# Four-layer image network: attention, gated convolution, spatial and non-local attention

A Trainium2 kernel in Tile, and a series of changes to it. Each change is traced through the code, then its result is given.

`fast_path` processes four 64x64x64 images; `layer0`, `layer2` and `layer3` append work items, and the `conv` and `misc` lanes feed `layer1` and the projection generators in between. Each item runs `fn()`, ticks both lanes, runs the functions in `due`, and ticks the lanes again, so the declared microseconds fix where every lane step stands in the code. TensorE writes products into three `ps` and two `acc` PSUM slots; ScalarE and VectorE carry them into SBUF tiles of the tags `big`, `e`, `t` and `pad`. `tc.manual_schedule` keeps TensorE, ScalarE and VectorE in code order. The softmaxes use fixed shifts, and a range check at the end starts `general_path` if any sum leaves its bounds.

## The inputs

The reference program's inputs, by name, type and shape:

~~~text
x: float32 [4, 64, 64, 64]
L0_conv_Wq: float32 [64, 64]
L0_conv_bq: float32 [64]
L0_conv_Wk: float32 [64, 64]
L0_conv_bk: float32 [64]
L0_conv_Wv: float32 [64, 64]
L0_conv_bv: float32 [64]
L0_conv_gamma: float32 [1]
L1_conv_ln1_g: float32 [64]
L1_conv_ln1_b: float32 [64]
L1_conv_pw1_w: float32 [64, 256]
L1_conv_pw1_b: float32 [256]
L1_conv_dw_w: float32 [3, 3, 1, 256]
L1_conv_dw_b: float32 [256]
L1_conv_sca_w: float32 [128, 128]
L1_conv_sca_b: float32 [128]
L1_conv_pw2_w: float32 [128, 64]
L1_conv_pw2_b: float32 [64]
L1_conv_beta: float32 [1, 1, 1, 64]
L1_conv_ln2_g: float32 [64]
L1_conv_ln2_b: float32 [64]
L1_conv_pw3_w: float32 [64, 256]
L1_conv_pw3_b: float32 [256]
L1_conv_pw4_w: float32 [128, 64]
L1_conv_pw4_b: float32 [64]
L1_conv_gamma: float32 [1, 1, 1, 64]
L3_conv_g_W: float32 [64, 32]
L3_conv_g_b: float32 [32]
L3_conv_phi_W: float32 [64, 32]
L3_conv_phi_b: float32 [32]
L3_conv_theta_W: float32 [64, 32]
L3_conv_theta_b: float32 [32]
L3_conv_w_W: float32 [32, 64]
L3_conv_w_b: float32 [64]
L3_conv_gamma: float32 [64]
L3_conv_beta: float32 [64]
~~~

## The kernel

This version passes the check below. Parts that the changes do not touch are left out, as marked.

~~~python
from contextlib import ExitStack
import concourse.bass as bass
import concourse.tile as tile
from concourse import mybir
from concourse.masks import make_identity
from concourse._compat import with_exitstack
F32 = mybir.dt.float32
AF = mybir.ActivationFunctionType
ALU = mybir.AluOpType
AX = mybir.AxisListType
PSUM = bass.MemoryType.PSUM
@with_exitstack
def general_path(ctx: ExitStack, tc: tile.TileContext, a: dict, out: bass.AP):
    nc = tc.nc
    B, H, W, C = a["x"].shape
    N = H * W
    assert (B, H, W, C) == (4, 64, 64, 64)
    EPS1, EPS3 = 1e-6, 1e-3
    const = ctx.enter_context(tc.tile_pool(name="const", bufs=1))
    keep = ctx.enter_context(tc.tile_pool(name="keep", bufs=1))
    big = ctx.enter_context(tc.tile_pool(name="big", bufs=3))
    xp = ctx.enter_context(tc.tile_pool(name="xp", bufs=3))
    wk = ctx.enter_context(tc.tile_pool(name="wk", bufs=8))
    vp = ctx.enter_context(tc.tile_pool(name="vp", bufs=1))
    sm = ctx.enter_context(tc.tile_pool(name="sm", bufs=3))
    pp = ctx.enter_context(tc.tile_pool(name="pp", bufs=2, space=PSUM))
    pa = ctx.enter_context(tc.tile_pool(name="pa", bufs=2, space=PSUM))
    def new_ps():
        return pp.tile([128, 1024], F32, tag="ps", name="ps")
    def new_acc():
        return pa.tile([128, 1024], F32, tag="acc", name="acc")
    def new_wk():
        return wk.tile([128, 1024], F32, tag="wk", name="wk")
    def new_big():
        return big.tile([128, 66 * 66], F32, tag="big", name="big")
    def new_x():
        return xp.tile([128, 32 * 65], F32, tag="x", name="x")[:, 0:2048]
    def new_xp():
        t = xp.tile([128, 32 * 65], F32, tag="x", name="x")
        return t.rearrange("p (w h) -> p w h", h=65)
# ... lines 41 to 43 left out
    xr = keep.tile([128, 2, N], F32, name="xr")
    wy = keep.tile([128, 2, W, C], F32, name="wy")
# ... lines 46 to 50 left out
    ident = const.tile([128, 128], F32, name="ident")
    make_identity(nc, ident)
    jmat = const.tile([128, 128], F32, name="jmat")
# ... lines 54 to 56 left out
    cmat = const.tile([128, 128], F32, name="cmat")
    nc.vector.tensor_sub(cmat, ident, jmat)
    bnmat = const.tile([128, 128], F32, name="bnmat")
    nc.gpsimd.memset(bnmat, 1.0 / (B * N))
    ones = const.tile([128, 64], F32, name="ones")
    nc.gpsimd.memset(ones, 1.0)
    eps1 = const.tile([128, 1], F32, name="eps1")
    nc.gpsimd.memset(eps1, EPS1)
    eps3 = const.tile([128, 1], F32, name="eps3")
# ... lines 66 to 83 left out
    rows = const.tile([n_rows, 128], F32, name="rows")
# ... lines 85 to 97 left out
    vec = const.tile([128, n_rows], F32, name="vec")
# ... lines 99 to 104 left out
    def V(nm, i=0, lo=0, hi=128):
        k = col[nm] + i
        return vec[lo:hi, k : k + 1]
    gam0 = const.tile([128, 1], F32, name="gam0")
# ... lines 109 to 111 left out
    def bcast_rows(nm):
        n = a[nm].shape[0]
        t = const.tile([128, n], F32, name="bc_" + nm)
        nc.gpsimd.dma_start(
            out=t, in_=a[nm].rearrange("(o n) -> o n", o=1).to_broadcast([128, n])
        )
        return t
# ... lines 119 to 123 left out
    def load2(nm):
        n = a[nm].shape[1]
        t = const.tile([128, n], F32, name="w_" + nm)
        for d in range(2):
            nc.gpsimd.dma_start(out=t[64 * d : 64 * d + 64, :], in_=a[nm])
        return t
# ... lines 130 to 133 left out
    def doubled(nm):
        n = a[nm].shape[1]
        t = const.tile([128, 2, 64], F32, name="d_" + nm)
        if n < 64:
            nc.gpsimd.memset(t, 0.0)
        for d in range(2):
            for e in range(2):
                nc.gpsimd.dma_start(out=t[64 * d : 64 * d + 64, e, 0:n], in_=a[nm])
        return t.rearrange("p e n -> p (e n)")
# ... lines 143 to 146 left out
    sca = const.tile([128, 128], F32, name="sca")
    nc.gpsimd.dma_start(out=sca, in_=a["L1_conv_sca_w"])
    pw2 = const.tile([128, C], F32, name="pw2")
    nc.gpsimd.dma_start(out=pw2, in_=a["L1_conv_pw2_w"])
    pw4 = const.tile([128, C], F32, name="pw4")
    nc.gpsimd.dma_start(out=pw4, in_=a["L1_conv_pw4_w"])
    www = const.tile([128, 65], F32, name="www")
# ... lines 154 to 157 left out
    diag = const.tile([128, 9, 128], F32, name="diag")
    for k in range(9):
        nc.vector.tensor_scalar_mul(diag[:, k, :], ident, V("L1_conv_dw_w", 2 * k))
    pwb = const.tile([128, 2, 2], F32, name="pwb")
# ... lines 162 to 168 left out
    resb = const.tile([128, 2], F32, name="resb")
    nc.vector.tensor_mul(resb[:, 0:1], V("L1_conv_pw2_b"), V("L1_conv_beta"))
    nc.vector.tensor_mul(resb[:, 1:2], V("L1_conv_pw4_b"), V("L1_conv_gamma"))
    def load_x(bp):
        xs = [new_x(), new_x()]
        for g in range(4):
            ps = new_ps()
            for i in range(8):
                nc.tensor.transpose(
                    ps[:, bass.ts(i, 128)], xr[:, bp, bass.ts(8 * g + i, 128)], ident
                )
            v = ps.rearrange("p (i b h) -> p i b h", i=8, b=2)
            for i, copy in enumerate((nc.vector.tensor_copy, nc.scalar.copy)):
                dst = xs[i][:, bass.ts(g, 512)].rearrange("p (i h) -> p i h", h=H)
                copy(dst, v[:, :, i, :])
        return xs
    def tok(x, s, j):
        if len(x.shape) == 3:
            return x[64 * s : 64 * s + 64, bass.ts(j, 8), 0:64]
        return x[64 * s : 64 * s + 64, bass.ts(j, 512)]
    def layer0(x):
# ... lines 190 to 198 left out
        v = vp.tile([128, 32, C], F32, tag="v", name="v")
# ... lines 200 to 216 left out
        for t in range(33):
            now = None
            if t < 32:
                e = [new_wk() for _ in range(4)]
                nmx = sm.tile([128, 4], F32, tag="nmx", name="nmx")
                sums = sm.tile([128, 4], F32, tag="sums", name="sums")
                vq = sm.tile([128, 4, C], F32, tag="vq", name="vq")
# ... lines 224 to 248 left out
            if now:
                nm = sm.tile([128, 1], F32, tag="nm", name="nm")
                nc.vector.tensor_reduce(nm, nmx, AX.X, ALU.min)
                wr = sm.tile([128, 4], F32, tag="wr", name="wr")
                act(wr, nmx, AF.Exp, bias=nm, scale=-1.0)
                tot = sm.tile([128, 1], F32, tag="tot", name="tot")
                prod = sm.tile([128, 4], F32, tag="prod", name="prod")
                stt(prod, sums, 1.0, wr, ALU.mult, ALU.mult, accum_out=tot)
                rec = sm.tile([128, 1], F32, tag="rec", name="rec")
# ... lines 258 to 268 left out
    def norm(x, g):
        y = new_xp()
        for j in range(4):
            ps = new_ps()
            xs = x[:, bass.ts(j, 512)]
            mm(ps[:, 0:512], cmat, xs, start=True, stop=True)
            t = new_wk()
            act(t[:, 0:512], ps[:, 0:512], AF.Square)
            mm(ps[:, 512:1024], jmat, t[:, 0:512], start=True, stop=True)
            act(t[:, 512:1024], ps[:, 512:1024], AF.Sqrt, bias=eps1)
            nc.vector.reciprocal(t[:, 0:512], t[:, 512:1024])
            stt(
                y[:, bass.ts(j, 8), 0:64],
                ps[:, 0:512].rearrange("p (w h) -> p w h", h=H),
                g,
                t[:, 0:512].rearrange("p (w h) -> p w h", h=H),
                ALU.mult,
                ALU.mult,
            )
        return y
    def layer1(x):
# ... lines 290 to 316 left out
        ysum = sm.tile([128, 4], F32, tag="ysum", name="ysum")
# ... lines 318 to 347 left out
        ytot = sm.tile([128, 1], F32, tag="ytot", name="ytot")
# ... lines 349 to 351 left out
        ch = sm.tile([128, 1], F32, tag="ch", name="ch")
        nc.vector.tensor_scalar(ch, ps[:, 0:1], 1.0 / N, V("L1_conv_sca_b"), ALU.mult, ALU.add)
        pw2s = sm.tile([128, C], F32, tag="pw2s", name="pw2s")
# ... lines 355 to 397 left out
    def neg_max(nmr, lhs, rhs, chunks):
        mx = sm.tile([128, 8, 4], F32, tag="mx", name="mx")
# ... lines 400 to 405 left out
        nm = sm.tile([128, 8], F32, tag="nm8", name="nm8")
# ... lines 407 to 410 left out
    def layer2(x, b):
# ... lines 412 to 421 left out
        def maxima(ib):
            nmr = sm.tile([8, 128], F32, tag="nmr", name="nmr")
            neg_max(
                nmr,
                lambda r, ic: ko[0:64, bass.ts(ic, 128)],
                lambda r, jc: ko[0:64, bass.ts(jc, 512)],
                range(8 * ib, 8 * ib + 8),
            )
            nc.sync.dma_start(
                out=qm[64:65, bass.ts(ib, 1024)].rearrange("o (t n) -> o t n", t=8), in_=nmr
            )
# ... lines 433 to 480 left out
    def layer3(b):
# ... lines 482 to 502 left out
        gx = vp.tile([128, 32, 33], F32, tag="gx", name="gx")
# ... lines 504 to 519 left out
        def maxima(nb):
            nmr = sm.tile([8, 128], F32, tag="nmr", name="nmr")
# ... lines 522 to 534 left out
        for nb in range(4):
# ... lines 536 to 567 left out
            for r in range(2):
                rows_ = slice(64 * r, 64 * r + 33)
                nc.vector.tensor_copy(y[rows_, 0:512], acc[rows_, bass.ts(r, 512)])
            for r in range(2):
                rows_ = slice(64 * r, 64 * r + 33)
# ... lines 573 to 576 left out
                rec = sm.tile([128, 8], F32, tag="rec8", name="rec8")[p0 : p0 + 64, :]
# ... lines 578 to 583 left out
                )
    xs = None
    for b in range(B):
        if b % 2 == 0:
# ... lines 588 to 592 left out
    def channel_mean(src):
        ps = new_ps()
        for bp in range(2):
            part = sm.tile([128, C], F32, tag="part", name="part")
            nc.vector.tensor_reduce(part, src(bp).rearrange("p w c -> p c w"), AX.X, ALU.add)
            mm(ps[:, 0:C], bnmat, part, start=bp == 0, stop=bp == 1)
        return ps[:, 0:C]
    mean = const.tile([128, C], F32, name="mean")
    nc.vector.tensor_copy(mean, channel_mean(lambda bp: wy[:, bp]))
    def squares(bp):
        nc.vector.tensor_sub(wy[:, bp], wy[:, bp], mean.unsqueeze(1).to_broadcast([128, W, C]))
        t = new_big()[:, 0:N].rearrange("p (w c) -> p w c", c=C)
        act(t, wy[:, bp], AF.Square)
        return t
    scale = const.tile([128, C], F32, name="scale")
    act(scale, channel_mean(squares), AF.Sqrt, bias=eps3)
    nc.vector.reciprocal(scale, scale)
    nc.vector.tensor_mul(scale, scale, gam3)
    for bp in range(2):
        dst = out[2 * bp : 2 * bp + 2].rearrange("b h w c -> (b h) (w c)")
        for g in range(4):
# ... lines 614 to 616 left out
            nc.gpsimd.tensor_add(xv, xv, bet3.unsqueeze(1).to_broadcast([128, 16, C]))
            nc.vector.tensor_mul(wvv, wvv, scale.unsqueeze(1).to_broadcast([128, 16, C]))
            nc.vector.tensor_add(xv, xv, wvv)
            nc.sync.dma_start(out=dst[:, cols], in_=xr[:, bp, cols])
SHIFT0, SHIFT2 = -38.0, -80.0
LO, HI = 1e-26, 1e26
@with_exitstack
def fast_path(ctx: ExitStack, tc: tile.TileContext, a: dict, out: bass.AP, bad):
    nc = tc.nc
    B, H, W, C = a["x"].shape
    N = H * W
    assert (B, H, W, C) == (4, 64, 64, 64)
    EPS1, EPS3 = 1e-6, 1e-3
    const = ctx.enter_context(tc.tile_pool(name="const", bufs=1))
    keep = ctx.enter_context(tc.tile_pool(name="keep", bufs=1))
    big = ctx.enter_context(tc.tile_pool(name="big", bufs=5))
    ep = ctx.enter_context(tc.tile_pool(name="ep", bufs=6))
    tp = ctx.enter_context(tc.tile_pool(name="tp", bufs=2))
    xn = ctx.enter_context(tc.tile_pool(name="xn", bufs=1))
    sm = ctx.enter_context(tc.tile_pool(name="sm", bufs=2))
    pp = ctx.enter_context(tc.tile_pool(name="pp", bufs=3, space=PSUM))
    pa = ctx.enter_context(tc.tile_pool(name="pa", bufs=2, space=PSUM))
    PW = 65
    def new_ps(name="ps"):
        return pp.tile([128, 1024], F32, tag="ps", name=name)
    def new_acc(name="acc"):
        return pa.tile([128, 512], F32, tag="acc", name=name)
    def new_e(name="e"):
        return ep.tile([128, 2048], F32, tag="e", name=name)
    def new_t(name="t"):
        return tp.tile([128, 1024], F32, tag="t", name=name)
    def new_big(name):
        return big.tile([128, 4096], F32, tag="big", name=name)
    def new_pad(name="pad"):
        return big.tile([128, 66 * PW + 2], F32, tag="pad", name=name, bufs=1)
    mm = nc.tensor.matmul
    act = nc.scalar.activation
    stt = nc.vector.scalar_tensor_tensor
    X = keep.tile([128, B, 2048], F32, name="X")
    by_rows = "h (q p w) c -> p h q (w c)"
    rows_x = []
    for b in range(B):
        if b % 2 == 0:
            both = new_big("xr")
        t = both[:, bass.ts(b % 2, 2048)].rearrange("p (q n) -> p q n", n=128)
        src = a["x"][b].rearrange(by_rows, p=2, w=2)
        for g in range(2):
            for p in range(2):
                nc.sync.dma_start(
                    out=t[64 * p : 64 * p + 64, bass.ts(g, 8)], in_=src[p, :, bass.ts(g, 8)]
                )
        rows_x.append(t)
    ident = const.tile([128, 128], F32, name="ident")
    make_identity(nc, ident)
    cmat = const.tile([128, 128], F32, name="cmat")
    nc.gpsimd.memset(cmat, 0.0)
    sel = new_t("sel")[:, 0:128]
    nc.gpsimd.memset(sel, 0.0)
    for s in range(2):
        nc.gpsimd.memset(cmat[64 * s : 64 * s + 64, 64 * s : 64 * s + 64], -1.0 / C)
        nc.gpsimd.memset(sel[64 * s : 64 * s + 64, s:128:32], 1.0)
    nc.vector.tensor_add(cmat, cmat, ident)
    jsel = const.tile([128, 32], F32, name="jsel")
    nc.vector.tensor_scalar_mul(jsel, sel[:, 0:32], 1.0 / C)
    bsel = const.tile([128, 128], F32, name="bsel")
    ps = new_ps()
    nc.tensor.transpose(ps[:, 0:128], sel, ident)
    nc.vector.tensor_copy(bsel, ps[:, 0:128])
    eps1 = const.tile([128, 1], F32, name="eps1")
    nc.gpsimd.memset(eps1, EPS1)
    eps3 = const.tile([128, 1], F32, name="eps3")
    nc.gpsimd.memset(eps3, EPS3)
    ones = const.tile([128, 64], F32, name="ones")
    nc.gpsimd.memset(ones, 1.0)
    def blocks(nm, weight, n_out, places, width):
        t = const.tile([128, width], F32, name=nm)
        nc.gpsimd.memset(t, 0.0)
        for s, o in places:
            nc.gpsimd.dma_start(out=t[64 * s : 64 * s + 64, o : o + n_out], in_=a[weight])
        return t
# ... lines 697 to 727 left out
    vec = const.tile([128, n_rows], F32, name="vec")
# ... lines 729 to 731 left out
    def V(nm, i=0, lo=0, hi=128):
        k = col[nm] + i
        return vec[lo:hi, k : k + 1]
    gam0 = const.tile([128, 1], F32, name="gam0")
# ... lines 736 to 738 left out
    def bcast_rows(nm):
        n = a[nm].shape[0]
        t = const.tile([128, n], F32, name="bc_" + nm)
        nc.gpsimd.dma_start(
            out=t, in_=a[nm].rearrange("(o n) -> o n", o=1).to_broadcast([128, n])
        )
        return t
# ... lines 746 to 748 left out
    sca = const.tile([128, 128], F32, name="sca")
    nc.gpsimd.dma_start(out=sca, in_=a["L1_conv_sca_w"])
    pw2 = const.tile([128, C], F32, name="pw2")
    nc.gpsimd.dma_start(out=pw2, in_=a["L1_conv_pw2_w"])
    pw3 = blocks("pw3", "L1_conv_pw3_w", 256, [(0, 0), (1, 0)], 256)
    pw4 = const.tile([128, C], F32, name="pw4")
# ... lines 755 to 762 left out
    for jj in range(2):
        t = const.tile([128, 128], F32, name=f"wo{jj}")
# ... lines 765 to 769 left out
    pwb = const.tile([128, 2, 2], F32, name="pwb")
# ... lines 771 to 777 left out
    resb = const.tile([128, 2], F32, name="resb")
    nc.vector.tensor_mul(resb[:, 0:1], V("L1_conv_pw2_b"), V("L1_conv_beta"))
    nc.vector.tensor_mul(resb[:, 1:2], V("L1_conv_pw4_b"), V("L1_conv_gamma"))
    sums0 = const.tile([128, B, 32], F32, name="sums0")
    sums2 = const.tile([128, B, 32], F32, name="sums2")
    ext3 = const.tile([128, B, 2, 2], F32, name="ext3")
    bst = const.tile([128, B, 2, 2, 6], F32, name="bst")
    def load_x(b):
        for g in range(2):
            ps = new_ps()
            for i in range(8):
                nc.tensor.transpose(ps[:, bass.ts(i, 128)], rows_x[b][:, 8 * g + i, :], ident)
            (nc.vector.tensor_copy if g else nc.scalar.copy)(X[:, b, bass.ts(g, 1024)], ps)
            yield 3.0
    def tok(x, s, j):
        return x[64 * s : 64 * s + 64, bass.ts(j, 512)]
    items, due = [], {}
    def at(i, fn):
        due.setdefault(i, []).append(fn)
    class Lane:
        def __init__(self):
            self.now, self.next, self.gens = 0.0, 0.0, []
        def add(self, *gens):
            if not self.gens:
                self.next = self.now
            self.gens += gens
        def step(self):
            try:
                self.next = max(self.next, self.now - 8.0) + next(self.gens[0])
            except StopIteration:
                self.gens.pop(0)
        def tick(self, us):
            self.now += us
            while self.gens and self.next <= self.now:
                self.step()
        def drain(self):
            while self.gens:
                self.step()
    conv, misc = Lane(), Lane()
    class Image:
        pass
    im = [Image() for _ in range(B)]
    def project0(b):
        x, m = X[:, b], im[b]
        m.q, kv = new_big("q"), new_big("kv")
        m.k = kv[:, 0:2048]
        m.v = kv[:, 2048:4096].rearrange("p (t c) -> p t c", c=C)
        for j in range(4):
            ps = new_ps()
            for s in range(2):
                mm(
                    ps[:, bass.ts(s, 512)], wq[64 * s : 64 * s + 64, :], tok(x, s, j),
                    start=True, stop=True,
                )
            nc.vector.tensor_scalar_add(
                m.q[:, 0:N].rearrange("p (s n) -> p s n", s=2)[:, :, bass.ts(j, 512)],
                ps.rearrange("p (s n) -> p s n", s=2),
                V("L0_conv_bq"),
            )
            yield 3.0
        for j in range(2):
            ps = new_ps()
            for i in range(2):
                mm(ps[:, bass.ts(i, 512)], wk, x[:, bass.ts(2 * j + i, 512)], start=True, stop=True)
            act(m.k[:, bass.ts(j, 1024)], ps, AF.Identity, bias=V("L0_conv_bk"))
            yield 3.0
        for j in range(2):
            ps = new_ps()
            for i in range(8):
                mm(ps[:, bass.ts(i, 128)], x[:, bass.ts(8 * j + i, 128)], wv, start=True, stop=True)
            for s in range(2):
                nc.vector.tensor_add(
                    m.v[:, 16 * s + 8 * j : 16 * s + 8 * j + 8, :],
                    ps.rearrange("p (t s c) -> p t s c", s=2, c=C)[:, :, s, :],
                    bv.unsqueeze(1).to_broadcast([128, 8, C]),
                )
            yield 3.0
    def layer0(b):
        x, m, first = X[:, b], im[b], len(items)
        tiles = {}
        def scores(t):
            es = [new_e() for _ in range(2)]
            zs = sm.tile([128, 4], F32, tag="zs", name="zs", bufs=4)
            vq = sm.tile([128, C], F32, tag="vq", name="vq", bufs=4)
            for g in range(4):
                ps = new_ps()
                for r in range(2):
                    rows_ = slice(64 * r, 64 * r + 64)
                    mm(
                        ps[:, bass.ts(r, 512)], m.q[rows_, bass.ts(t, 128)],
                        m.k[rows_, bass.ts(g, 512)], start=True, stop=True,
                    )
                act(
                    es[g // 2][:, bass.ts(g % 2, 1024)], ps, AF.Exp, bias=SHIFT0,
                    accum_out=zs[:, g : g + 1],
                )
            tiles[t] = es, vq, zs
        def scale(t):
            es, vq, zs = tiles[t]
            tot = sums0[:, b, t : t + 1]
            nc.vector.tensor_reduce(tot, zs, AX.X, ALU.add)
            rec = sm.tile([128, 1], F32, tag="rec", name="rec")
            nc.vector.reciprocal(rec, tot)
            nc.vector.tensor_scalar_mul(vq, m.v[:, t, :], rec)
        def products(p, half):
            accs = [new_acc() for _ in range(2)]
            for t in (2 * p, 2 * p + 1):
                es, vq, _ = tiles[t]
                for g in range(2):
                    for r in range(2):
                        mm(
                            accs[g][64 * r : 64 * r + 64, :], vq,
                            es[half][:, 1024 * g + 512 * r : 1024 * g + 512 * r + 512],
                            start=t == 2 * p, stop=t == 2 * p + 1,
                        )
            for g in range(2):
                xs = x[:, bass.ts(2 * half + g, 512)]
                stt(xs, accs[g], gam0, xs, ALU.mult, ALU.add)
        for t in range(32):
            items.append((lambda t=t: scores(t), 3.6))
        for p in range(16):
            for half in range(2):
                at(first + 2 * p + 2 + half, lambda p=p, half=half: products(p, half))
        for t in range(32):
            at(first + t, lambda t=t: scale(t))
    def norm(x, g, y):
        var = None
        for jp in range(2):
            ps = new_ps()
            for i in range(2):
                mm(ps[:, bass.ts(i, 512)], cmat, x[:, bass.ts(2 * jp + i, 512)], start=True, stop=True)
            t = new_t()
            act(t, ps, AF.Square)
            nc.vector.tensor_copy(y[:, bass.ts(jp, 1024)], ps)
            yield 7.0
            if var is None:
                var = new_ps("var")
            for i in range(2):
                p = 32 * (2 * jp + i)
                mm(var[p : p + 32, 0:512], jsel, t[:, bass.ts(i, 512)], start=True, stop=True)
        t = new_t()
        act(t[:, 0:512], var[:, 0:512], AF.Sqrt, bias=eps1)
        nc.vector.reciprocal(t[:, 512:1024], t[:, 0:512])
        yield 10.0
        for jp in range(2):
            ps = new_ps()
            for i in range(2):
                p = 32 * (2 * jp + i)
                mm(
                    ps[:, bass.ts(i, 512)], bsel[p : p + 32, :], t[p : p + 32, 512:1024],
                    start=True, stop=True,
                )
            ys = y[:, bass.ts(jp, 1024)]
            stt(ys, ps, g, ys, ALU.mult, ALU.mult)
            yield 3.5
    def layer1(b):
        x = X[:, b]
        y = xn.tile([128, 2048], F32, tag="xn", name="xn")
        yield from norm(x, V("L1_conv_ln1_g"), y)
        yg = new_big("yg")[:, 0:N].rearrange("p (w h) -> p w h", h=H)
        ysum = sm.tile([128, 4], F32, tag="ysum", name="ysum")
        for r in (1, 0):
# ... lines 940 to 946 left out
            for j in range(4):
# ... lines 948 to 953 left out
                for s in range(2):
# ... lines 955 to 958 left out
                    )
                yield 3.5
            for j in range(4):
                w0 = 16 * j
                y2 = yg[:, w0 : w0 + 16, :]
                out_ = y2 if r else new_t("y1").rearrange("p (w h) -> p w h", h=H)
                for k in range(9):
                    o = (w0 + k % 3) * PW + k // 3
                    win = pad[:, o : o + 16 * PW].rearrange("p (w h) -> p w h", h=PW)[:, :, 0:H]
                    wt = V("L1_conv_dw_w", 2 * k + r)
                    if k == 0:
                        nc.vector.tensor_scalar(out_, win, wt, V("L1_conv_dw_b", r), ALU.mult, ALU.add)
                    else:
                        stt(out_, win, wt, out_, ALU.mult, ALU.add)
                    yield 1.8
                if not r:
                    stt(y2, out_, 1.0, y2, ALU.mult, ALU.mult, accum_out=ysum[:, j : j + 1])
                    yield 1.8
        ytot = sm.tile([128, 1], F32, tag="ytot", name="ytot")
        nc.vector.tensor_reduce(ytot, ysum, AX.X, ALU.add)
        yield 3.5
        ps = new_ps()
        mm(ps[:, 0:1], sca, ytot, start=True, stop=True)
        ch = sm.tile([128, 1], F32, tag="ch", name="ch")
        nc.vector.tensor_scalar(ch, ps[:, 0:1], 1.0 / N, V("L1_conv_sca_b"), ALU.mult, ALU.add)
        pw2s = sm.tile([128, C], F32, tag="pw2s", name="pw2s")
        nc.vector.tensor_scalar_mul(pw2s, pw2, ch)
        yield 3.5
        for j in range(4):
            ps = new_ps()
            for s in range(2):
# ... lines 990 to 993 left out
                )
            t = new_t()
            act(t[:, 0:512], ps[:, 0:512], AF.Identity, bias=resb[:, 0:1], scale=V("L1_conv_beta"))
            xs = x[:, bass.ts(j, 512)]
            nc.vector.tensor_add(xs, xs, t[:, 0:512])
            yield 3.5
        z = xn.tile([128, 2048], F32, tag="xn", name="xn")
        yield from norm(x, V("L1_conv_ln2_g"), z)
        for j in range(4):
            t, u = new_t(), new_t("u")
            for s in range(2):
                ps = new_ps()
# ... lines 1006 to 1011 left out
                act(t[:, cols], ps[:, 0:512], AF.Identity, bias=pwb[:, 1, 0:1])
                stt(u[:, cols], ps[:, 512:1024], pwb[:, 1, 1:2], t[:, cols], ALU.add, ALU.mult)
                yield 3.5
            ps = new_ps()
            for s in range(2):
                mm(ps[64 * s : 64 * s + 64, 0:512], pw4, u[:, bass.ts(s, 512)], start=True, stop=True)
            act(t[:, 0:512], ps[:, 0:512], AF.Identity, bias=resb[:, 1:2], scale=V("L1_conv_gamma"))
            xs = x[:, bass.ts(j, 512)]
            nc.vector.tensor_add(xs, xs, t[:, 0:512])
            yield 3.5
    def features2(b):
        x = X[:, b]
        im[b].ko = ko = new_big("ko")
        kv = ko[:, 0:N].rearrange("p (a e n) -> p a e n", e=2, n=128)
        for g in range(2):
            ps = new_ps()
            for i in range(8):
                nc.tensor.transpose(ps[:, bass.ts(i, 128)], x[:, bass.ts(8 * g + i, 128)], ident)
            for e in range(2):
                src = ps[64 * e : 64 * e + 64, :].rearrange("p (a n) -> p a n", n=128)
                for d, copy in enumerate((nc.vector.tensor_copy, nc.scalar.copy)):
                    copy(kv[64 * d : 64 * d + 64, bass.ts(g, 8), e, :], src)
            yield 7.0
    def layer2(b):
        x, m, first = X[:, b], im[b], len(items)
        xw = x.rearrange("p (w h) -> p w h", h=H)
        m.ph = None
        m.zs = sm.tile([128, 32, 4], F32, tag="zs2", name="zs2")
        es, acc = {}, {}
        def scores(n):
            ib = n // 8
            for jb in range(4 * (n % 8), 4 * (n % 8) + 4):
                ps = new_ps()
                for r in range(2):
                    rows_ = slice(64 * r, 64 * r + 64)
                    mm(
                        ps[:, bass.ts(r, 512)], m.ko[rows_, bass.ts(jb, 128)],
                        m.ko[rows_, bass.ts(2 * ib + r, 512)], start=True, stop=True,
                    )
                if jb % 2 == 0:
                    e = new_e()
                es[n, jb] = e[:, bass.ts(jb % 2, 1024)]
                act(es[n, jb], ps, AF.Exp, bias=SHIFT2, accum_out=m.zs[:, jb, ib : ib + 1])
        def products(n):
            ib = n // 8
            if n % 8 == 0:
                acc[0] = new_acc()
            for jb in range(4 * (n % 8), 4 * (n % 8) + 4):
                for r in range(2):
                    mm(
                        acc[0][64 * r : 64 * r + 64, :], xw[:, jb, :], es[n, jb][:, bass.ts(r, 512)],
                        start=jb == 0, stop=jb == 31,
                    )
            if n % 8 == 7:
                if m.ph is None:
                    m.ph = new_big("ph")
                nc.vector.tensor_copy(m.ph[:, 2048:2560], acc[0])
        def turn(ib):
            ps = new_ps()
            for i in range(4):
                nc.tensor.transpose(
                    ps[:, bass.ts(i, 128)], m.ph[:, 2048 + 128 * i : 2176 + 128 * i], ident
                )
            nc.vector.tensor_copy(
                m.ph[:, bass.ts(ib, 512)].rearrange("p (r q h) -> p q r h", r=2, q=4),
                ps[:, 0:512].rearrange("p (q r h) -> p q r h", q=4, r=2),
            )
        for n in range(32):
            items.append((lambda n=n: scores(n), 4.6))
            at(first + n + 1, lambda n=n: products(n))
            if n % 8 == 7:
                at(first + n + 2, lambda n=n: turn(n // 8))
    def close2(b):
        x, m = X[:, b], im[b]
        nc.vector.tensor_reduce(sums2[:, b, :], m.zs, AX.X, ALU.add)
        rz = sm.tile([128, 32], F32, tag="rz2", name="rz2")
        nc.vector.reciprocal(rz, sums2[:, b, :])
        for i in range(4):
            d = m.ph[:, bass.ts(i, 512)].rearrange("p (w h) -> p w h", h=H)
            nc.vector.tensor_mul(d, d, rz[:, bass.ts(i, 8)].unsqueeze(2).to_broadcast([128, 8, H]))
            xs = x[:, bass.ts(i, 512)]
            nc.vector.tensor_add(xs, xs, m.ph[:, bass.ts(i, 512)])
            yield 2.0
    wys = {}
    def open3(b):
        x, m = X[:, b], im[b]
        m.tg = new_big("tg")
        m.th = m.tg[:, 0:1024]
        m.gx = m.tg[:, 1024:2048].rearrange("p (t d) -> p t d", d=32)
        ps = new_ps()
        for nb in range(2):
            for jj in range(2):
                mm(
                    ps[:, bass.ts(nb, 512)], thw[jj], x[:, bass.ts(2 * nb + jj, 512)],
                    start=jj == 0, stop=jj == 1,
                )
        nc.vector.tensor_scalar_add(m.th, ps, V("L3_conv_theta_b"))
        yield 3.5
        for j in range(4):
            ps = new_ps()
            for s in range(2):
                mm(
                    ps[:, bass.ts(s, 512)], phw[64 * s : 64 * s + 64, :], tok(x, s, j),
                    start=True, stop=True,
                )
            nc.vector.tensor_scalar_add(
                m.ph[:, 0:N].rearrange("p (s n) -> p s n", s=2)[:, :, bass.ts(j, 512)],
                ps.rearrange("p (s n) -> p s n", s=2), V("L3_conv_phi_b"),
            )
            yield 3.5
        ps = new_ps()
        for t in range(16):
            mm(ps[:, bass.ts(t, 64)], x[:, bass.ts(t, 128)], gw, start=True, stop=True)
        for s in range(2):
            nc.vector.tensor_add(
                m.gx[:, bass.ts(s, 16), :],
                ps.rearrange("p (t s d) -> p t s d", s=2, d=32)[:, :, s, :],
                gb.unsqueeze(1).to_broadcast([128, 16, 32]),
            )
        yield 3.5
    def layer3(b):
        m, first = im[b], len(items)
        es, st = {}, {}
        def scores(n):
            nb, mc = n // 32, n % 32
            e = es[n] = new_e()
            tiles = [new_ps(), new_ps()]
            for k in range(4):
                rows_ = slice(32 * k, 32 * k + 32)
                mm(
                    tiles[k // 2][:, bass.ts(k % 2, 512)], m.ph[rows_, bass.ts(mc, 128)],
                    m.th[rows_, bass.ts(nb, 512)], start=True, stop=True,
                )
            for kp in range(2):
                act(e[:, bass.ts(kp, 1024)], tiles[kp], AF.Exp)
        def products(n):
            nb, mc = n // 32, n % 32
            e, esum = es[n], m.tg[:, 2048:4096]
            if mc == 0:
                st["y"] = new_acc()
            for k in range(4):
                mm(
                    st["y"][32 * k : 32 * k + 32, :], m.gx[:, mc, :], e[:, bass.ts(k, 512)],
                    start=mc == 0, stop=mc == 31,
                )
            if mc % 10 == 9:
                if mc == 9:
                    st["z"] = new_acc("accz")
                for k in range(4):
                    mm(
                        st["z"][32 * k : 32 * k + 32, :], ones[:, 0:32], e[:, bass.ts(k, 512)],
                        start=mc == 9, stop=False,
                    )
            elif mc == 1:
                nc.vector.tensor_add(esum, es[n - 1], e)
            elif mc:
                nc.vector.tensor_add(esum, esum, e)
            if mc == 31:
                st["yz"] = new_t("yz")
                nc.scalar.copy(st["yz"][:, 0:512], st["y"])
        def totals():
            z, yz = st["z"], st["yz"]
            for k in range(4):
                mm(
                    z[32 * k : 32 * k + 32, :], ones[:, 0:32], m.tg[:, 2048 + 512 * k : 2560 + 512 * k],
                    start=False, stop=True,
                )
            nc.vector.reciprocal(yz[:, 512:1024], z)
            nc.vector.tensor_mul(yz[:, 0:512], yz[:, 0:512], yz[:, 512:1024])
        def close(nb):
            yz = st["yz"]
            if b % 2 == 0 and nb == 0:
                wys["pair"] = new_big("wy") if b else new_pad("wy")
            if nb == 0:
                wys[b] = wys["pair"][:, bass.ts(b % 2, 2048)]
            ps = new_ps()
            for jj in range(2):
                mm(ps[:, bass.ts(jj, 512)], wo[jj], yz[:, 0:512], start=True, stop=True)
            wy = wys[b][:, bass.ts(nb, 1024)]
            act(wy, ps, AF.Identity, bias=V("L3_conv_w_b"))
            for i in range(2):
                nc.vector.bn_stats(bst[:, b, nb, i, :], wy[:, bass.ts(i, 512)])
            for i, op in enumerate((ALU.max, ALU.min)):
                nc.vector.tensor_reduce(ext3[:, b, nb, i : i + 1], yz[:, 512:1024], AX.X, op)
        for n in range(64):
            items.append((lambda n=n: scores(n), 1.0))
            at(first + n + 2, lambda n=n: products(n))
            if n % 32 == 31:
                at(first + n + 4, totals)
                at(first + n + 8, lambda n=n: close(n // 32))
    conv_from, misc_from, misc_to = {}, {}, {}
    for b in range(B):
        if b:
            misc_to[len(items)] = True
        layer0(b)
        if b + 1 < B:
            gens = [load_x(i) for i in range(1, B)] if b == 0 else []
            misc_from[32 * b + 2 if b == 0 else 32 * b + 16] = gens + [project0(b + 1)]
        conv_from[32 * b + 34] = layer1(b)
    misc_from[112] = [features2(0)]
    for b in range(B):
        misc_to[len(items)] = True
        f = len(items)
        layer2(b)
        more = [features2(b + 1)] if b + 1 < B else []
        if b == 0:
            misc_from[f + 16] = more
        else:
            misc_from[f + 3] = [close2(b - 1), open3(b - 1)]
            misc_from[f + 22] = more
            misc_to[len(items)] = True
            layer3(b - 1)
    f = len(items)
    misc_from[f - 56] = [close2(B - 1), open3(B - 1)]
    misc_to[f] = True
    layer3(B - 1)
    for gen in (load_x(0), project0(0)):
        for _ in gen:
            pass
    def run():
        for i in range(max(max(due) + 1, len(items))):
            if i in misc_to:
                misc.drain()
            if i in misc_from:
                misc.add(*misc_from[i])
            if i in conv_from:
                conv.add(conv_from[i])
            us = 1.0
            if i < len(items):
                fn, us = items[i]
                fn()
            for lane in (conv, misc):
                lane.tick(us)
            for fn in due.get(i, []):
                fn()
            for lane in (conv, misc):
                lane.tick(us)
    with tc.manual_schedule(engines={mybir.EngineType.PE, mybir.EngineType.Activation, mybir.EngineType.DVE}):
        run()
    half = new_t("half")[:, 0:128]
    for i in range(2):
        nc.vector.tensor_scalar_mul(half[:, 64 * i : 64 * i + 64], ident[:, 0:64], 0.5)
    for i in range(2):
        cols = slice(64 * i, 64 * i + 64)
        stt(half[:, cols], ident[:, 64:128], 0.5, half[:, cols], ALU.mult, ALU.add)
    mv = sm.tile([128, 2], F32, tag="mv", name="mv")
    nc.vector.bn_aggr(mv, bst.rearrange("p b n i s -> p (b n i s)"))
    ps = new_ps()
    mm(ps[:, 0:1], half, mv[:, 0:1], start=True, stop=True)
    mean = sm.tile([128, 1], F32, tag="mean", name="mean")
    nc.vector.tensor_copy(mean, ps[:, 0:1])
    dm = sm.tile([128, 1], F32, tag="dm", name="dm")
# ... lines 1264 to 1267 left out
    scale = sm.tile([128, 1], F32, tag="scale", name="scale")
    act(scale, ps[:, 512:513], AF.Sqrt, bias=eps3)
    nc.vector.reciprocal(scale, scale)
    nc.vector.tensor_mul(scale, scale, V("L3_conv_gamma"))
    shift = sm.tile([128, 1], F32, tag="shift", name="shift")
    nc.vector.tensor_mul(shift, scale, mean)
    nc.vector.tensor_sub(shift, V("L3_conv_beta"), shift)
    for b in range(B):
        dst = out[b].rearrange(by_rows, p=2, w=2)
        for g in range(2):
            cols = bass.ts(g, 1024)
            xs, ws = X[:, b, cols], wys[b][:, cols]
            act(ws, ws, AF.Identity, bias=shift, scale=scale)
            nc.vector.tensor_add(xs, xs, ws)
            ps = new_ps()
            for i in range(8):
                nc.tensor.transpose(
                    ps[:, bass.ts(i, 128)], X[:, b, bass.ts(8 * g + i, 128)], ident
                )
            o = new_e("o")[:, 0:1024]
# ... lines 1288 to 1300 left out
    good = sm.tile([128, 3], F32, tag="good", name="good")
    total = 0
    for i, (v, lo, hi) in enumerate(vals):
        n = v.shape[1]
        total += 128 * n
        t = new_t("inside")
        nc.vector.tensor_scalar(t[:, 0:n], v, lo, None, ALU.is_ge)
        stt(t[:, 0:n], v, hi, t[:, 0:n], ALU.is_le, ALU.mult, accum_out=good[:, i : i + 1])
    ps = new_ps()
    mm(ps[0:1, 0:3], ones[:, 0:1], good, start=True, stop=True)
    cnt = sm.tile([1, 1], F32, tag="cnt", name="cnt")
    nc.vector.tensor_reduce(cnt, ps[0:1, 0:3], AX.X, ALU.add)
    nc.vector.tensor_scalar(bad, cnt, -1.0, float(total), ALU.mult, ALU.add)
@with_exitstack
def conv_seq_kernel(ctx: ExitStack, tc: tile.TileContext, a: dict, out: bass.AP):
    nc = tc.nc
    flag = ctx.enter_context(tc.tile_pool(name="flag", bufs=1))
    bad = flag.tile([1, 1], mybir.dt.int32, name="bad")
    fast_path(tc, a, out, bad)
    n_bad = nc.values_load(bad[0:1, 0:1], min_val=0, max_val=1 << 20)
    with tc.If(n_bad > 0):
        general_path(tc, a, out)
_INS = [
# ... lines 1324 to 1330 left out
_OUTS = [((4, 64, 64, 64), "float32")]
def kernel(**inputs):
# ... lines 1333 to 1339 left out
    for name in _INS:
        v = _np.ascontiguousarray(inputs[name])
        arrays[f"in_{name}_dram"] = v
        args[name] = nc.dram_tensor(
            f"in_{name}_dram", v.shape, _mybir.dt.from_np(v.dtype), kind="ExternalInput"
        ).ap()
    outs = [
        nc.dram_tensor(f"out_{i}_dram", shape, _mybir.dt.from_np(_np.dtype(dtype)), kind="ExternalOutput").ap()
# ... lines 1348 to 1354 left out
~~~

## The check

Each version is built for the chip and then run in the instruction-level simulator with its race detector on. The run must end, and the outputs must be finite and agree with the reference within bounds. A version can fail by a data race (a PSUM bank conflict among them), a semaphore race, a deadlock, NaN or inf, wrong values, a read of memory that it has not written, or a refusal by the build. The simulator fills memory that was never written with NaN and refuses most reads of bytes that still belong to an earlier tile. Tile gives a tile its slot at its first write; tiles of one tag take their slots in the order in which the code first writes them, while other ready work may be reordered; a deadlock over slots is found when the kernel is built.

## Change 1, to the kernel above

~~~diff
--- before.py
+++ after.py
@@ -1197,8 +1197,8 @@
             items.append((lambda n=n: scores(n), 1.0))
             at(first + n + 2, lambda n=n: products(n))
             if n % 32 == 31:
-                at(first + n + 4, totals)
-                at(first + n + 8, lambda n=n: close(n // 32))
+                at(first + n + 3, totals)
+                at(first + n + 6, lambda n=n: close(n // 32))
     conv_from, misc_from, misc_to = {}, {}, {}
     for b in range(B):
         if b:
~~~

The change runs `totals` one item earlier and `close` two items earlier after each half of `layer3`. Two things are to be checked: whether `totals` follows the last `products` of its half and reads `m.tg[:, 2048:4096]` before the next half overwrites it, and whether `close` reads `st["yz"]` after `totals` has finished it and before its slot or dictionary entry is replaced.

`products(31)` is due at `first + 33` and adds the last `e` to `esum`. `totals` now stands at `first + 34`. `products(32)` shares that item but was appended one loop pass later, and with `mc == 0` it leaves `esum` alone. The overwrite, `nc.vector.tensor_add(esum, es[n - 1], e)` with `mc == 1`, belongs to `products(33)` at `first + 35`. So `totals` reads the finished sum of its own half, and `st["z"]` stays until `products(41)` at `first + 43`.

`st["yz"]` is made in `products(31)`, completed in `totals` and read by `close` at `first + 37`. The entry changes in `products(63)` at `first + 65`. The printed yields of four `layer1` passes, 4 x 289.8 us from item 34, run out at item 180, before `layer3(0)` begins at 192, so one `yz` at a time uses the two `t` slots.

The pair tile that `close` takes at item 421 joins `ph` and `tg` of images 2 and 3, which makes five tiles in five `big` slots.

Verdict: it passes the check.

Result: the version passed the check.

## Change 2, on top of change 1

~~~diff
--- before.py
+++ after.py
@@ -1063,21 +1063,20 @@
                         start=jb == 0, stop=jb == 31,
                     )
             if n % 8 == 7:
-                if m.ph is None:
-                    m.ph = new_big("ph")
-                nc.vector.tensor_copy(m.ph[:, 2048:2560], acc[0])
+                acc[1] = new_t("o")
+                nc.vector.tensor_copy(acc[1][:, 0:512], acc[0])
         def turn(ib):
+            if m.ph is None:
+                m.ph = new_big("ph")
             ps = new_ps()
             for i in range(4):
-                nc.tensor.transpose(
-                    ps[:, bass.ts(i, 128)], m.ph[:, 2048 + 128 * i : 2176 + 128 * i], ident
-                )
+                nc.tensor.transpose(ps[:, bass.ts(i, 128)], acc[1][:, bass.ts(i, 128)], ident)
             nc.vector.tensor_copy(
                 m.ph[:, bass.ts(ib, 512)].rearrange("p (r q h) -> p q r h", r=2, q=4),
                 ps[:, 0:512].rearrange("p (q r h) -> p q r h", q=4, r=2),
             )
         for n in range(32):
-            items.append((lambda n=n: scores(n), 4.6))
+            items.append((lambda n=n: scores(n), 3.6))
             at(first + n + 1, lambda n=n: products(n))
             if n % 8 == 7:
                 at(first + n + 2, lambda n=n: turn(n // 8))
~~~

The change stages `acc[0]` in a `new_t("o")` tile instead of `m.ph`, creates `m.ph` in `turn`, and lowers the `layer2` item cost to 3.6. Two things are to be checked: whether `acc[1]` and the tiles of `layer1` fit the two `t` slots in the fixed engine order, and whether each `ko` and `ph` finds a `big` slot that `yg` releases earlier in that order.

Beside `layer1`, `acc[1]` is written at items 136, 144 and on to 192, and `turn` reads it one item later. The printed yields of one `layer1` sum to 289.8 us from item 34, at 7.2 us per item through 191. At item 192 the lane is 269.2 us into `layer1(3)`: `t, u = new_t(), new_t("u")` of `j == 2` fill both `t` slots. The `pw4` matmul that frees `u` is issued at item 195, behind `turn` at 193, which needs `acc[1]`. This place closes a circle.

Another circle stands at item 182, earlier in every engine's order, and is met first. There `ko` of image 1, `ph` of images 0 and 1, `tg` of image 0 and `yg` of image 3 hold the five `big` slots when `features2(2)` writes `ko`. The pw2 blocks with `bias=resb[:, 0:1]` consume `yg` up to item 184. The `ko` copies stop VectorE and ScalarE. Two `features2` tiles and one pw2 block keep all three `ps` slots, `scores(23)` waits on TensorE, and the remaining `yg` reads stand behind it.

Verdict: it deadlocks.

Result: the version deadlocked.

~~~text
DeadlockException: Deadlock detected!
Tile ko_7731 (needed by I-7741, InstTensorCopy from kernel.py::1033) is waiting for a slot of tag 'big' of pool 'big' (bufs=5); all of that tag's slots are held by ko_6353, ph_6114, ph_7299, tg_7105, yg_6914.
Tile ps_7772 (needed by I-7773, InstMatmult from kernel.py::1047) is waiting for a slot of tag 'ps' (without tag= or offset=, a tile's tag is its name) of pool 'pp' (bufs=3); all of that tag's slots are held by ps_7732, ps_7753, ps_7759.
If the tiles on a line above must be live at the same time, raise bufs= for their tag or give some of them another tag.
  line 1349, in kernel: with _tile.TileContext(nc) as tc:
~~~

## Change 3, on top of change 1

~~~diff
--- before.py
+++ after.py
@@ -857,7 +857,7 @@
         tiles = {}
         def scores(t):
             es = [new_e() for _ in range(2)]
-            zs = sm.tile([128, 4], F32, tag="zs", name="zs", bufs=4)
+            zs = sm.tile([128, 4], F32, tag="zs", name="zs")
             vq = sm.tile([128, C], F32, tag="vq", name="vq", bufs=4)
             for g in range(4):
                 ps = new_ps()
@@ -871,18 +871,16 @@
                     es[g // 2][:, bass.ts(g % 2, 1024)], ps, AF.Exp, bias=SHIFT0,
                     accum_out=zs[:, g : g + 1],
                 )
-            tiles[t] = es, vq, zs
-        def scale(t):
-            es, vq, zs = tiles[t]
             tot = sums0[:, b, t : t + 1]
             nc.vector.tensor_reduce(tot, zs, AX.X, ALU.add)
             rec = sm.tile([128, 1], F32, tag="rec", name="rec")
             nc.vector.reciprocal(rec, tot)
             nc.vector.tensor_scalar_mul(vq, m.v[:, t, :], rec)
+            tiles[t] = es, vq
         def products(p, half):
             accs = [new_acc() for _ in range(2)]
             for t in (2 * p, 2 * p + 1):
-                es, vq, _ = tiles[t]
+                es, vq = tiles[t]
                 for g in range(2):
                     for r in range(2):
                         mm(
@@ -898,8 +896,6 @@
         for p in range(16):
             for half in range(2):
                 at(first + 2 * p + 2 + half, lambda p=p, half=half: products(p, half))
-        for t in range(32):
-            at(first + t, lambda t=t: scale(t))
     def norm(x, g, y):
         var = None
         for jp in range(2):
@@ -970,10 +966,10 @@
                         nc.vector.tensor_scalar(out_, win, wt, V("L1_conv_dw_b", r), ALU.mult, ALU.add)
                     else:
                         stt(out_, win, wt, out_, ALU.mult, ALU.add)
-                    yield 1.8
+                    yield 1.7
                 if not r:
                     stt(y2, out_, 1.0, y2, ALU.mult, ALU.mult, accum_out=ysum[:, j : j + 1])
-                    yield 1.8
+                    yield 1.7
         ytot = sm.tile([128, 1], F32, tag="ytot", name="ytot")
         nc.vector.tensor_reduce(ytot, ysum, AX.X, ALU.add)
         yield 3.5
@@ -1063,21 +1059,20 @@
                         start=jb == 0, stop=jb == 31,
                     )
             if n % 8 == 7:
-                if m.ph is None:
-                    m.ph = new_big("ph")
-                nc.vector.tensor_copy(m.ph[:, 2048:2560], acc[0])
+                acc[1] = new_t("o")
+                nc.vector.tensor_copy(acc[1][:, 0:512], acc[0])
         def turn(ib):
+            if m.ph is None:
+                m.ph = new_big("ph")
             ps = new_ps()
             for i in range(4):
-                nc.tensor.transpose(
-                    ps[:, bass.ts(i, 128)], m.ph[:, 2048 + 128 * i : 2176 + 128 * i], ident
-                )
+                nc.tensor.transpose(ps[:, bass.ts(i, 128)], acc[1][:, bass.ts(i, 128)], ident)
             nc.vector.tensor_copy(
                 m.ph[:, bass.ts(ib, 512)].rearrange("p (r q h) -> p q r h", r=2, q=4),
                 ps[:, 0:512].rearrange("p (q r h) -> p q r h", q=4, r=2),
             )
         for n in range(32):
-            items.append((lambda n=n: scores(n), 4.6))
+            items.append((lambda n=n: scores(n), 3.6))
             at(first + n + 1, lambda n=n: products(n))
             if n % 8 == 7:
                 at(first + n + 2, lambda n=n: turn(n // 8))
@@ -1217,8 +1212,7 @@
         if b == 0:
             misc_from[f + 16] = more
         else:
-            misc_from[f + 3] = [close2(b - 1), open3(b - 1)]
-            misc_from[f + 22] = more
+            misc_from[f + 3] = [close2(b - 1), open3(b - 1)] + more
             misc_to[len(items)] = True
             layer3(b - 1)
     f = len(items)
@@ -1228,26 +1222,23 @@
     for gen in (load_x(0), project0(0)):
         for _ in gen:
             pass
-    def run():
-        for i in range(max(max(due) + 1, len(items))):
-            if i in misc_to:
-                misc.drain()
-            if i in misc_from:
-                misc.add(*misc_from[i])
-            if i in conv_from:
-                conv.add(conv_from[i])
-            us = 1.0
-            if i < len(items):
-                fn, us = items[i]
-                fn()
-            for lane in (conv, misc):
-                lane.tick(us)
-            for fn in due.get(i, []):
-                fn()
-            for lane in (conv, misc):
-                lane.tick(us)
-    with tc.manual_schedule(engines={mybir.EngineType.PE, mybir.EngineType.Activation, mybir.EngineType.DVE}):
-        run()
+    for i in range(max(max(due) + 1, len(items))):
+        if i in misc_to:
+            misc.drain()
+        if i in misc_from:
+            misc.add(*misc_from[i])
+        if i in conv_from:
+            conv.add(conv_from[i])
+        us = 1.0
+        if i < len(items):
+            fn, us = items[i]
+            fn()
+        for lane in (conv, misc):
+            lane.tick(us)
+        for fn in due.get(i, []):
+            fn()
+        for lane in (conv, misc):
+            lane.tick(us)
     half = new_t("half")[:, 0:128]
     for i in range(2):
         nc.vector.tensor_scalar_mul(half[:, 64 * i : 64 * i + 64], ident[:, 0:64], 0.5)
~~~

The change folds `scale` into `scores`, stages `acc[0]` in a `t` tile, alters costs, queues `features2` earlier, and drops `tc.manual_schedule`. Two things are to be checked: whether `acc[1]`, the `layer1` tiles and the `ps` tiles can take their slots in code order without a cyclic wait, and whether `yg`, `ko`, `ph` and `tg` can do so in five `big` slots.

`acc[1] = new_t("o")` is written every eighth item from 136 to 192, and `turn` transposes it one item later. With 1.7 us steps the printed yields of one `layer1` sum to 282.2 us from item 34, at 7.2 us per item. The writes fall 173.6 and 231.2 us into `layer1(2)`, then 6.6, 64.2, 121.8, 179.4 and 237.0 us into `layer1(3)`, which ends at item 190. At each, at most one `layer1` tile is still unread. After 237.0 us `t` and `u` follow: `u` waits for `acc[1]`, two blocks keep a `ps` each, and `turn` transposes through the third, which frees `acc[1]`. The later writes, at 264 to 288 and 360 to 384, fall between the `yz` tiles, which end at 261 and 357 and begin at 321 and 417.

`ko` of image 2 comes at item 167 beside `ko` 1, `ph` 0, `tg` 0 and `yg` 3, which fills five slots. `ph` 1, at item 169, is the sixth, and without `tc.manual_schedule` only its copies wait. The `turn` calls at 169 and 177 keep two `ps` slots. The third serves `scores` and the pw2 blocks, which finish `yg` at item 180 and need nothing from `ph`.

Verdict: it passes the check.

Result: the version passed the check.

## Change 4, to the kernel above

~~~diff
--- before.py
+++ after.py
@@ -629,7 +629,7 @@
     EPS1, EPS3 = 1e-6, 1e-3
     const = ctx.enter_context(tc.tile_pool(name="const", bufs=1))
     keep = ctx.enter_context(tc.tile_pool(name="keep", bufs=1))
-    big = ctx.enter_context(tc.tile_pool(name="big", bufs=5))
+    big = ctx.enter_context(tc.tile_pool(name="big", bufs=3))
     ep = ctx.enter_context(tc.tile_pool(name="ep", bufs=6))
     tp = ctx.enter_context(tc.tile_pool(name="tp", bufs=2))
     xn = ctx.enter_context(tc.tile_pool(name="xn", bufs=1))
@@ -970,10 +970,10 @@
                         nc.vector.tensor_scalar(out_, win, wt, V("L1_conv_dw_b", r), ALU.mult, ALU.add)
                     else:
                         stt(out_, win, wt, out_, ALU.mult, ALU.add)
-                    yield 1.8
+                    yield 1.7
                 if not r:
                     stt(y2, out_, 1.0, y2, ALU.mult, ALU.mult, accum_out=ysum[:, j : j + 1])
-                    yield 1.8
+                    yield 1.7
         ytot = sm.tile([128, 1], F32, tag="ytot", name="ytot")
         nc.vector.tensor_reduce(ytot, ysum, AX.X, ALU.add)
         yield 3.5
@@ -1064,7 +1064,7 @@
                     )
             if n % 8 == 7:
                 if m.ph is None:
-                    m.ph = new_big("ph")
+                    m.ph = big.tile([128, 4096], F32, tag="phx", name="phx", bufs=2)
                 nc.vector.tensor_copy(m.ph[:, 2048:2560], acc[0])
         def turn(ib):
             ps = new_ps()
@@ -1077,7 +1077,7 @@
                 ps[:, 0:512].rearrange("p (q r h) -> p q r h", q=4, r=2),
             )
         for n in range(32):
-            items.append((lambda n=n: scores(n), 4.6))
+            items.append((lambda n=n: scores(n), 3.6))
             at(first + n + 1, lambda n=n: products(n))
             if n % 8 == 7:
                 at(first + n + 2, lambda n=n: turn(n // 8))
@@ -1197,7 +1197,7 @@
             items.append((lambda n=n: scores(n), 1.0))
             at(first + n + 2, lambda n=n: products(n))
             if n % 32 == 31:
-                at(first + n + 4, totals)
+                at(first + n + 5, totals)
                 at(first + n + 8, lambda n=n: close(n // 32))
     conv_from, misc_from, misc_to = {}, {}, {}
     for b in range(B):
~~~

The change cuts the `big` pool to three slots, gives `m.ph` its own two-slot tag `phx`, lowers two lane costs, and runs `totals` one item later. Two things are to be checked: whether `xr`, `q`, `kv` and `yg` can share three `big` slots without a cyclic wait, and whether `totals` reads `m.tg[:, 2048:4096]` before `products` of the next half overwrites it.

Two `xr` tiles, each shared by two images, sit in `big`, and `project0(0)` adds `q` as the third and then `kv`. The first `xr` is last read by `load_x(1)`, the second by `load_x(3)`, and `q` by `scores(31)`; all of these come after `project0(0)` in the code. The first write to `kv`, `act(m.k[:, bass.ts(j, 1024)], ps, AF.Identity, bias=V("L0_conv_bk"))`, finds no slot. The two `m.k` blocks and the first `m.v` block keep all three `ps` slots, and the second `m.v` block waits for one. The transposes of `load_x(1)` need a `ps` later in that tag's order, and `scores` needs `m.k`. So `kv` waits for `xr` or `q`, these wait for `ps`, and `ps` waits for `kv`.

`totals` now stands at `first + 36`, while `products(33)` at `first + 35` runs `nc.vector.tensor_add(esum, es[n - 1], e)` over `m.tg[:, 2048:4096]`. `totals` would add sums of the wrong half, a second fault. The deadlock is met first, because it is found when the kernel is built, before any value exists.

Verdict: it deadlocks.

Result: the version deadlocked.

~~~text
DeadlockException: Deadlock detected!
Tile pad_2259 (needed by I-2260, InstMemset from kernel.py::941) is waiting for a slot of tag 'pad' (without tag= or offset=, a tile's tag is its name) of pool 'big' (bufs=1); all of that tag's slots are held by pad_1813.
Tile kv_261 (needed by I-281, InstActivation from kernel.py::842) is waiting for a slot of tag 'big' of pool 'big' (bufs=3); all of that tag's slots are held by q_260, xr_87, xr_96.
Tile ps_297 (needed by I-298, InstMatmult from kernel.py::847) is waiting for a slot of tag 'ps' (without tag= or offset=, a tile's tag is its name) of pool 'pp' (bufs=3); all of that tag's slots are held by ps_278, ps_282, ps_286.
If the tiles on a line above must be live at the same time, raise bufs= for their tag or give some of them another tag.
  line 1350, in kernel: with _tile.TileContext(nc) as tc:
~~~

## Change 5, on top of change 3

~~~diff
--- before.py
+++ after.py
@@ -871,6 +871,9 @@
                     es[g // 2][:, bass.ts(g % 2, 1024)], ps, AF.Exp, bias=SHIFT0,
                     accum_out=zs[:, g : g + 1],
                 )
+            tiles[t] = es, vq, zs
+        def scale(t):
+            es, vq, zs = tiles[t]
             tot = sums0[:, b, t : t + 1]
             nc.vector.tensor_reduce(tot, zs, AX.X, ALU.add)
             rec = sm.tile([128, 1], F32, tag="rec", name="rec")
@@ -896,6 +899,8 @@
         for p in range(16):
             for half in range(2):
                 at(first + 2 * p + 2 + half, lambda p=p, half=half: products(p, half))
+        for t in range(32):
+            at(first + t, lambda t=t: scale(t))
     def norm(x, g, y):
         var = None
         for jp in range(2):
@@ -966,10 +971,10 @@
                         nc.vector.tensor_scalar(out_, win, wt, V("L1_conv_dw_b", r), ALU.mult, ALU.add)
                     else:
                         stt(out_, win, wt, out_, ALU.mult, ALU.add)
-                    yield 1.7
+                    yield 1.8
                 if not r:
                     stt(y2, out_, 1.0, y2, ALU.mult, ALU.mult, accum_out=ysum[:, j : j + 1])
-                    yield 1.7
+                    yield 1.8
         ytot = sm.tile([128, 1], F32, tag="ytot", name="ytot")
         nc.vector.tensor_reduce(ytot, ysum, AX.X, ALU.add)
         yield 3.5
@@ -1192,8 +1197,8 @@
             items.append((lambda n=n: scores(n), 1.0))
             at(first + n + 2, lambda n=n: products(n))
             if n % 32 == 31:
-                at(first + n + 3, totals)
-                at(first + n + 6, lambda n=n: close(n // 32))
+                at(first + n + 4, totals)
+                at(first + n + 8, lambda n=n: close(n // 32))
     conv_from, misc_from, misc_to = {}, {}, {}
     for b in range(B):
         if b:
~~~

The change makes `scale` a separate step again, restores the 1.8 convolution yields, and moves `totals` and `close` later. Two things are to be checked: whether `scale(t)` consumes its `zs` and leaves `tiles[t]` as the pair that `products` unpacks before `products` runs, and whether `yg`, `ko`, `ph` and `tg` take the five `big` slots without a cyclic wait under the new timing.

`scores(t)` stores `tiles[t] = es, vq, zs`. `scale(t)`, due in the same item, unpacks three names, reduces `zs` and ends in `tiles[t] = es, vq`. `products` for tiles `2p` and `2p + 1` is due from `first + 2 * p + 2`, one item after `scale(2p + 1)`, and unpacks two names. This place holds.

`ph` of image 1, sixth in `big` at item 169, waits for `yg` of image 3. Its pw2 blocks are issued by item 184 through the `ps` slot that two `turn` calls leave. This place holds too.

With 1.8 us steps the printed yields of one `layer1` sum to 289.8 us. The first tick of item 192 brings the lane 269.2 us into `layer1(3)`: `t` and `u` of `j == 2` fill both `t` slots. `products(31)` then writes `acc[1] = new_t("o")`. Items now give 2 us, so the `pw4` matmul that reads `u` comes at item 195, and `turn` at 193. Its `ps`, first written from `acc[1]`, precedes the `pw4` one in the tag. `acc[1]` waits for `t` or `u`, these for the later `ps`, and that for `acc[1]`.

Verdict: it deadlocks.

Result: the version deadlocked.

~~~text
DeadlockException: Deadlock detected!
Tile o_8118 (needed by I-8119, InstTensorCopy from kernel.py::1068) is waiting for a slot of tag 't' of pool 'tp' (bufs=2); all of that tag's slots are held by t_8103, u_8104.
If the tiles on a line above must be live at the same time, raise bufs= for their tag or give some of them another tag.
  line 1346, in kernel: with _tile.TileContext(nc) as tc:
~~~

## Change 6, on top of change 3

~~~diff
--- before.py
+++ after.py
@@ -1192,8 +1192,8 @@
             items.append((lambda n=n: scores(n), 1.0))
             at(first + n + 2, lambda n=n: products(n))
             if n % 32 == 31:
-                at(first + n + 3, totals)
-                at(first + n + 6, lambda n=n: close(n // 32))
+                at(first + n + 4, totals)
+                at(first + n + 8, lambda n=n: close(n // 32))
     conv_from, misc_from, misc_to = {}, {}, {}
     for b in range(B):
         if b:
~~~

The change runs `totals` one item later and `close` two items later after each half of `layer3`. Two things are to be checked: whether `totals` is written ahead of the `products` call that overwrites `m.tg[:, 2048:4096]` for the next half, and whether `st["yz"]` can hold its `t` slot until `close` without a cyclic wait against later `new_t` tiles.

For `n = 31`, `at(first + n + 4, totals)` gives item `first + 35`. `products(33)`, whose `mc == 1` branch runs `nc.vector.tensor_add(esum, es[n - 1], e)`, is due in the same item. `totals` was appended when `n` was 31 and `products(33)` when `n` was 33, and `for fn in due.get(i, []):` keeps that order. The matmuls of `totals` are therefore written first, and the tracked write-after-read dependency holds the add behind them. `products(32)` at `first + 34` does not touch `esum`, and `st["z"]` stays until `first + 43`.

`st["yz"]` lives from `first + 33` to `first + 39` and from `first + 65` to `first + 71`, with `first` at 192, 288, 384 and 448. `layer2` writes `acc[1]` at items 264 to 288 and 360 to 384, while the neighbouring `yz` tiles end at 263 and 359 and begin at 321 and 417. The printed yields of four `layer1` passes, 4 x 282.2 us, run out at item 190. So `yz` holds one of two `t` slots, and its last read waits for no later `t` tile.

Verdict: it passes the check.

Result: the version passed the check.

## Change 7, to the kernel above

~~~diff
--- before.py
+++ after.py
@@ -1077,7 +1077,7 @@
                 ps[:, 0:512].rearrange("p (q r h) -> p q r h", q=4, r=2),
             )
         for n in range(32):
-            items.append((lambda n=n: scores(n), 4.6))
+            items.append((lambda n=n: scores(n), 3.6))
             at(first + n + 1, lambda n=n: products(n))
             if n % 8 == 7:
                 at(first + n + 2, lambda n=n: turn(n // 8))
~~~

The change lowers the declared cost of each `layer2` item from 4.6 to 3.6, so the `conv` and `misc` lanes advance less per item. Two things are to be checked: whether `layer1(b)` has issued all its updates of `X[:, b]` before `features2(b)` reads them, and whether each `ko` finds a `big` slot whose earlier tile, `yg` included, is released earlier in the fixed engine order.

The printed yields of one `layer1` sum to 289.8 us. The `conv` lane starts at item 34 and now gains 7.2 us per item through 191, then 2 us. The last `nc.vector.tensor_add(xs, xs, t[:, 0:512])` of images 0 to 3 falls in items 73, 114, 154 and 201; `features2` starts at 112, 144, 182 and 278. This place holds.

At item 182 five `big` tiles are live: `ko` of image 1, read until 191, `ph` of images 0 and 1, `tg` of image 0 and `yg` of image 3. The pw2 blocks with `bias=resb[:, 0:1]`, which consume `yg`, come from the second tick of 182 to item 184. `features2(2)` starts in the first tick, and its copies into `ko` stop VectorE and ScalarE.

Its two tiles and the first pw2 block then keep all three `ps` slots. `scores(23)` waits for one on TensorE, with three pw2 blocks behind it. `ko` waits for `yg`, `yg` for TensorE, TensorE for `ps`, and `ps` for the engines stopped at `ko`.

Verdict: it deadlocks.

Result: the version deadlocked.

~~~text
DeadlockException: Deadlock detected!
Tile ko_7725 (needed by I-7735, InstTensorCopy from kernel.py::1033) is waiting for a slot of tag 'big' of pool 'big' (bufs=5); all of that tag's slots are held by ko_6352, ph_6089, ph_7271, tg_7101, yg_6911.
Tile ps_7766 (needed by I-7767, InstMatmult from kernel.py::1047) is waiting for a slot of tag 'ps' (without tag= or offset=, a tile's tag is its name) of pool 'pp' (bufs=3); all of that tag's slots are held by ps_7726, ps_7747, ps_7753.
If the tiles on a line above must be live at the same time, raise bufs= for their tag or give some of them another tag.
  line 1350, in kernel: with _tile.TileContext(nc) as tc:
~~~
